# A change to a kernel

A Trainium2 kernel in raw Bass. Each change is traced through the code before it is run; then its result is given, and at the end why.

## The inputs

From the reference program:

~~~python
kernel_name = 'mk_seq_preln_d1_jaxref_r4_6cd3c4'
_drawn_inputs = setup_inputs
def setup_inputs(seed: int=0):
    np.random.seed(seed)
    _w = jnp.asarray
    def _L0_attn_setup():
        import jax, jax.numpy as jnp
        import numpy as np
        D_MODEL = 512
        N_QUERY = 4
        N_HEAD = 8
        D_HEAD = D_MODEL // (N_QUERY * N_HEAD)
        D_KV = D_HEAD * N_HEAD
        BATCH, SEQ = (2, 512)
        key = jax.random.key(seed)
        ks = jax.random.split(key, 5)
        w_scale = 1.0 / np.sqrt(D_MODEL).astype(np.float32)
        x = jax.random.normal(ks[0], (BATCH, SEQ, D_MODEL), jnp.float32)
        Wq = jax.random.normal(ks[1], (D_MODEL, D_MODEL), jnp.float32) * w_scale
        Wk = jax.random.normal(ks[2], (D_KV, D_MODEL), jnp.float32) * w_scale
        Wv = jax.random.normal(ks[3], (D_KV, D_MODEL), jnp.float32) * w_scale
        memory = jax.random.normal(ks[4], (D_KV, D_KV), jnp.float32) * 0.02
        memory_norm = jnp.ones((D_KV, 1), jnp.float32)
        memory_weight = jnp.ones((1,), jnp.float32)
        return dict(x=x, Wq=Wq, Wk=Wk, Wv=Wv, memory=memory, memory_norm=memory_norm, memory_weight=memory_weight)
    _L0_attn_in = _L0_attn_setup()
    def _L0_ffn_setup():
        import jax, jax.numpy as jnp
        import numpy as np
        _FP8_DTYPE = jnp.float8_e4m3fn
        _FP8_MAX = 448.0
        key = jax.random.key(seed)
        k_x, k_w = jax.random.split(key)
        B, S, IN, OUT = (2, 2048, 512, 512)
        x = jax.random.normal(k_x, (B, S, IN), dtype=jnp.float32)
        w_f32 = jax.random.normal(k_w, (OUT, IN), dtype=jnp.float32) * 0.02
        weight = w_f32.astype(_FP8_DTYPE)
        weight_scale = jnp.asarray(1.5, dtype=jnp.float32)
        input_scale = jnp.asarray(0.75, dtype=jnp.bfloat16)
        return {'x': x, 'weight': weight, 'weight_scale': weight_scale, 'input_scale': input_scale}
    _L0_ffn_in = _L0_ffn_setup()
    _d = {'L0_attn_x': _L0_attn_in['x'], 'L0_attn_Wq': _L0_attn_in['Wq'], 'L0_attn_Wk': _L0_attn_in['Wk'], 'L0_attn_Wv': _L0_attn_in['Wv'], 'L0_attn_memory': _L0_attn_in['memory'], 'L0_attn_memory_norm': _L0_attn_in['memory_norm'], 'L0_attn_memory_weight': _L0_attn_in['memory_weight'], 'L0_ffn_weight': _L0_ffn_in['weight'], 'L0_ffn_weight_scale': _L0_ffn_in['weight_scale'], 'L0_ffn_input_scale': _L0_ffn_in['input_scale']}
    _x0 = _d['L0_attn_x']
    _d['L0_attn_x'] = jax.random.normal(jax.random.fold_in(jax.random.key(seed), 1), (2, 2048, 512), dtype=_x0.dtype)
    del _x0
    return _d
def setup_inputs(seed=0):
    import zlib
    import numpy as np
    out = dict(_drawn_inputs(seed))
    spreads = {'L0_attn_memory_norm': (1.0, 0.2)}
    factors = {'L0_attn_Wk': 2.805, 'L0_attn_Wv': 2.705}
    for name, (base, spread) in spreads.items():
        noise = np.random.default_rng([zlib.crc32(name.encode()), seed]).standard_normal(out[name].shape)
        drawn = base * np.exp(spread * noise) if base else spread * noise
        out[name] = jnp.asarray(drawn.astype(out[name].dtype))
    for name, factor in factors.items():
        out[name] = (out[name] * factor).astype(out[name].dtype)
    return out
~~~

## The kernel

This version passes the check below. Parts that the changes do not touch are left out, as marked.

~~~python
from contextlib import ExitStack
import concourse.bass as bass
import numpy as np
from concourse import mybir
from concourse.alu_op_type import AluOpType as ALU
F32 = mybir.dt.float32
BF16 = mybir.dt.bfloat16
I32 = mybir.dt.int32
U8 = mybir.dt.uint8
ACT = mybir.ActivationFunctionType
AX = mybir.AxisListType
MAX_OVER_PARTITIONS = bass.bass_isa.ReduceOp.max
P = 128
BATCH, SEQ, DM = 2, 2048, 512
HEADS, QG, DH = 8, 4, 16
KV = HEADS * DH
CH = 512
CPB = SEQ // CH
NG = BATCH * CPB
TPC = CH // P
KT = DM // P
NT = NG * TPC
ST = SEQ // P
VW = 32
SPLIT = 3
Q_PART = (0, 0, 0, 1, 1, 2)
# ... lines 27 to 32 stand in the diff
FP8_MAX = 448.0
ONE_FREE, TWO_FREE, THREE_FREE = 1, 2, 3
# ... lines 35 to 42 left out
GUARD_LIMIT = 130.0 / (SCALE * GUARD_MARGIN)
# ... lines 44 to 55 stand in the diff
        def sem(name):
            return ctx.enter_context(nc.semaphore(name))
        ps = ctx.enter_context(nc.psum_tensor("ps", [P, 8, 512], F32))
        resid = sb("resid", [P, NT, DM], F32)
# ... lines 60 to 65 left out
        k_sum = sb("k_sum", [P, NG], F32)
# ... lines 67 to 72 left out
        q_st = sb("q_st", [P, 2, QG * CH], BF16)
        k_st = sb("k_st", [P, 2, SEQ], BF16)
# ... lines 75 to 80 left out
        xnT = pool[:, 0:4096].rearrange("p (a k s) -> p a k s", a=2, k=KT)
        xn = pool[:, 4096:6144].rearrange("p (t d) -> p t d", t=TPC)
        wqT = sb("wqT", [P, KT, DM], F32)
        wkT = sb("wkT", [P, KT, KV], F32)
        wvT = sb("wvT", [P, KT, KV], F32)
        mem_aug = sb("mem_aug", [P, KV + 1], F32)
# ... lines 87 to 97 stand in the diff
        w_val = sb("w_val", [P, KT, DM], BF16)
# ... lines 99 to 102 left out
        moments = sb("moments", [P, 2, TPC, 2], F32)
# ... lines 104 to 110 stand in the diff
        widest = sb("widest", [P, 1], F32)
        guard_rest = sb("guard_rest", [P, BATCH], F32)
        guard_parts = sb("guard_parts", [P, BATCH, SPLIT], F32)
        guard_bf = sb("guard_bf", [P, BATCH, SPLIT], BF16)
        ones_row = sb("ones_row", [P, CH], BF16)
        guard_rows = sb("guard_rows", [P, SPLIT, CH], BF16)
        wide = sb("wide", [P, 1], I32)
        row_max = sb("row_max", [P, QG * TPC], F32)
        gm_space = w_val[:, :, :].rearrange("p k o -> p (k o)")[0:QG * TPC, :]
# ... lines 120 to 133 stand in the diff
        last_ffn_tp = [ps[:, i, 0:CH // 2].bitcast(BF16) for i in range(2)]
        last_ffn = [ps[:, 2 + t, :] for t in range(TPC)]
# ... lines 136 to 154 left out
        xn_ready = sem("xn_ready")
# ... lines 156 to 170 stand in the diff
        v_tile_ready = sem("v_tile_ready")
        v_stored = [sem(f"v_stored{i}") for i in range(2)]
        am_ready = sem("am_ready")
        am_used = sem("am_used")
        n2_used = sem("n2_used")
        rnorm_ready = sem("rnorm_ready")
# ... lines 177 to 186 left out
        gm_loaded = sem("gm_loaded")
# ... lines 188 to 193 left out
        operands_loaded = [sem(f"operands_loaded{i}") for i in range(2)]
# ... lines 195 to 197 left out
        acc_read = sem("acc_read")
# ... lines 199 to 213 left out
        def _(sp):
            def load_x(c, par):
# ... lines 216 to 222 stand in the diff
            sp.sem_inc(gm_stored, 16)
# ... lines 224 to 226 left out
            def store_parts(c, it, last):
                for par in range(2):
                    if not last:
# ... lines 230 to 247 stand in the diff
                    if last and par == 0:
                        store_guard(0)
            def store_guard(b):
                sp.wait_ge(guard_rows_ready, (b + 1) * SPLIT)
# ... lines 252 to 256 left out
            def prefetch(o):
                if o < 2:
                    load_qk(o, 0, o, o, operands_loaded[o])
                elif o == 2:
                    sp.wait_ge(guard_stored, 16 * CPB * SPLIT)
                    for h in range(2):
                        load_guard(h, h, operands_loaded[h])
                elif o == 3:
                    for h in range(2):
                        load_v(0, h, h)
# ... lines 267 to 279 stand in the diff
            def v_src(b4, h):
                return v_aug[bass.ds(b4, CPB), h, :, :].rearrange("c p w -> p c w")
            def load_guard(n, par, done):
                sp.dma_start(q_st[ROWS:AUG, par, :], guard[bass.ds(n, 1), :, :].rearrange("a i s -> (a i) s"))\
                    .then_inc(done, 16)
            with sp.Fori(0, NG // 2 - 1) as it:
                store_parts(2 * it, it, False)
# ... lines 287 to 293 stand in the diff
            sp.wait_ge(wide_ready, 1)
# ... lines 295 to 301 stand in the diff
                        sp.wait_ge(gm_stored, 16 * n + 16)
                        load_qk(n, g, h, 0, gm_loaded)
                        sp.wait_ge(gm_split, n + 1)
                        sp.dma_start(guard[bass.ds(n, 1), :, :].rearrange("a i (u p) -> u (a i) p", p=P),
                                     gm_parts[:, :, :]).then_inc(gm_stored, 16)
                sp.wait_ge(gm_stored, 16 * (NG * HEADS + 1))
# ... lines 308 to 314 stand in the diff
                sp.wait_ge(pv_done, (n - 1) * ST)
# ... lines 316 to 321 stand in the diff
                sp.wait_ge(y_ready, (g + 1) * TPC + ONE_FREE)
                sp.dma_start(out_tiles[:, bass.ds(g * TPC, TPC), :], y_out[:, :, :]).then_inc(y_stored, 16)
            for h in range(HEADS):
# ... lines 325 to 331 left out
            for t in range(TPC):
                sp.wait_ge(y_ready, (NG - 1) * TPC + t + 1 + ONE_FREE)
                sp.dma_start(out_tiles[:, NT - TPC + t, :], y_out[:, t, :]).then_inc(y_stored, 16)
            sp.wait_ge(y_stored, 16 * (NG + TPC))
        @block.gpsimd
        def _(pool_e):
# ... lines 338 to 371 left out
            def chunk(c, par, last, first_guard=False):
                for o in range(QG + 1):
                    if o == 2 and not last:
                        pool_e.wait_ge(sq_ready, c * (QG + 1) + o)
                        rstd_of(c + 1, 1 - par)
                        pool_e.wait_ge(rstd_ready, c + 2)
                    i = c * (QG + 1) + o
                    slot = (par * (QG + 1) + o) % 2
                    if o == 3 and first_guard:
                        pool_e.wait_ge(sq_ready, i)
                        bound_roots(0)
                        pool_e.wait_ge(bound_root, 1)
                    pool_e.wait_ge(part1_ready, i + 1)
                    pool_e.wait_ge(n2_ready, i)
                    pool_e.tensor_tensor(sq[:, slot, :], parts[:, o, 0, :], parts[:, o, 0, :], ALU.mult)\
                        .then_inc(sq_ready, 1)
# ... lines 388 to 401 left out
            with pool_e.Fori(0, NG) as g:
                pool_e.wait_ge(f_moments, g + 1)
                pool_e.tensor_tensor(var_eps[:, :], moments[:, 0, :, 1], eps[:, :], ALU.add).then_inc(f_eps, 1)
# ... lines 405 to 408 left out
        def _(act):
            act.dma_start(resid[:, 0:TPC, :], x_tiles[:, 0:TPC, :]).then_inc(x_loaded[0], 16)
# ... lines 411 to 415 left out
            act.dma_start(s_raw[:, :], input_scale.partition_broadcast(P)).then_inc(small_loaded, 16)
# ... lines 417 to 424 stand in the diff
            act.activation(e_neg, mem_w, ACT.Exp, scale=-1.0).then_inc(e_neg_ready, 1)
            for j in range(KT + 2):
                act.wait_ge(w_turned, j + 1)
                if j < KT:
                    dst = wqT[:, j, :]
                else:
                    dst = (wkT, wvT)[j - KT][:, :, :].rearrange("p k o -> p (k o)")
                src = ps[:, j, :]
                act.activation(dst, src, ACT.Copy).then_inc(w_copied, 1)
            def copy_xnT(c, par, ks, first=False):
                if not first:
                    act.wait_ge(v_proj_ready, c)
# ... lines 437 to 465 stand in the diff
                act.activation(v_tiles[:, par, :, :, 0:DH], vp.rearrange("p (t h d) -> p h t d", t=TPC, h=HEADS),
                               ACT.Copy, scale=w_dot).then_inc(v_tile_ready, 1)
# ... lines 468 to 478 stand in the diff
                    j, q = divmod(strips[0], QG)
                    act.wait_ge(scores_ready, pair * (2 * UNITS) + v + 1)
                    act.activation(probs[:, j % PTILES, q * CH:(q + len(strips)) * CH],
                                   sc[v % SLOTS][:, 0:len(strips), :].rearrange("p a b -> p (a b)"), ACT.Exp,
                                   scale=SCALE).then_inc(probs_ready, 1)
# ... lines 484 to 488 left out
        def _(pe):
            pe.sem_inc(v_proj_ready, ONE_FREE)
            pe.wait_ge(consts_set, 6)
            pe.wait_ge(wq_loaded, 16)
            for j in range(KT + 2):
                if j == KT:
                    pe.wait_ge(wkv_loaded, 32)
                for a in range(KT):
                    src = wq_raw[:, a, j * P:j * P + P] if j < KT else wkv_raw[:, j - KT, a * P:a * P + P]
# ... lines 498 to 506 left out
            def norms(c, par, o):
                i = c * (QG + 1) + o
                pe.wait_ge(sq_ready, i + 1)
# ... lines 510 to 545 stand in the diff
                if first_guard:
                    pe.wait_ge(bound_in, 2)
                for t in range(TPC):
                    for k in range(KT):
                        last = pe.matmul(vp[:, t * P:t * P + P], xnT[:, par, k, t * P:t * P + P], wvT[:, k, :],
                                         start=(k == 0), stop=(k == KT - 1))
                last.then_inc(v_proj_ready, 1)
                norms(c, par, QG)
                if not last_chunk:
                    turn_xn(c + 1, range(KT // 2, KT))
            pe.wait_ge(w_copied, 2)
# ... lines 557 to 577 stand in the diff
                            last = pe.matmul(ps[:, c4, :], q_st[0:ROWS, 0, u * P:u * P + P],
                                             k_st[0:ROWS, 0, c4 * CH:c4 * CH + CH], start=True, stop=True)
# ... lines 580 to 586 stand in the diff
                    j, q = divmod(strip, QG)
                    for c in range(P // VW):
                        keys = j * P + c * VW
                        last = pe.matmul(sc[u % SLOTS][VW * c:VW * c + VW, x, :], k_st[0:AUG, par, keys:keys + VW],
# ... lines 591 to 600 left out
            def ffn_turn(tile):
                pe.wait_ge(xq_ready, tile + 1)
                pe.wait_ge(y_ready, tile + ONE_FREE)
# ... lines 604 to 609 left out
            def ffn_product(tile, k):
                if k == 0:
                    pe.wait_ge(xqT_ready, tile + 1)
                for c in range(P // VW):
                    last = pe.matmul(ffn_ps[VW * c:VW * c + VW, :], xqT[:, k, VW * c:VW * c + VW], wT_ffn[:, k, :],
# ... lines 615 to 627 stand in the diff
                    pe.wait_ge(dec, 8)
                    pe.wait_ge(acc_read, 1 + TWO_FREE)
# ... lines 630 to 632 left out
                last.then_inc(wf_turned, 1)
# ... lines 634 to 647 stand in the diff
                                    pe.wait_ge(y_ready, ffn + ONE_FREE)
# ... lines 649 to 657 stand in the diff
                            if u == FFN_TURN_AT:
                                pe.wait_ge(acc_read, n + TWO_FREE)
# ... lines 660 to 684 left out
            for t in range(0, TPC, 2):
                last_ffn_turn(t)
                last_ffn_turn(t + 1)
                last_ffn_product(t)
# ... lines 689 to 696 stand in the diff
            dve.sem_inc(gm_scores_used, ONE_FREE)
            dve.sem_inc(y_ready, ONE_FREE)
# ... lines 699 to 719 left out
            dve.tensor_scalar(one_plus, e_neg, 1.0, None, ALU.add).then_inc(scal, 1)
            dve.wait_ge(scal, 1)
            dve.reciprocal(w_mem, one_plus).then_inc(scal, 1)
            dve.wait_ge(scal, 2)
            dve.tensor_scalar(w_dot, w_mem, -1.0, 1.0, ALU.mult, ALU.add).then_inc(scal, 1)
            dve.tensor_scalar(mem_aug[:, 0:KV], mem_aug[:, 0:KV], w_mem, None, ALU.mult).then_inc(scal, 1)
            dve.tensor_copy(s_col, s_raw[:, :]).then_inc(scal, 1)
# ... lines 727 to 753 stand in the diff
                chunks, step = slice(b * CPB, (b + 1) * CPB), b * GUARD_STEPS
                dve.tensor_reduce(k_total[:, b:b + 1], k_sum[:, chunks], AX.X, ALU.add).then_inc(gd, 1)
                dve.tensor_reduce(bound[:, 0, b:b + 1], norm2[:, chunks, 0:QG], AX.XY, ALU.max).then_inc(gd, 1)
                dve.tensor_reduce(bound[:, 1, b:b + 1], norm2[:, chunks, QG], AX.X, ALU.max).then_inc(gd, 1)
                dve.wait_ge(gd, step + 1)
                dve.scalar_tensor_tensor(k_mean_sq[:, b:b + 1], k_total[:, b:b + 1], 1.0 / SEQ ** 2, k_total[:, b:b + 1],
                                         ALU.mult, ALU.mult).then_inc(k_mean_ready, 1)
                dve.wait_ge(gd, step + 3)
                dve.tensor_tensor(bound[:, 2, b:b + 1], bound[:, 0, b:b + 1], bound[:, 1, b:b + 1], ALU.mult).then_inc(bound_in, 1)
            def guard_products(b):
                dve.wait_ge(k_mean_norm, b + 1)
                dve.tensor_tensor(bound[:, 3, b:b + 1], bound[:, 0, b:b + 1], k_norm[b], ALU.mult).then_inc(bound_in, 1)
            def guard_value(b):
# ... lines 767 to 776 left out
                dve.tensor_tensor(guard_rest[:, b:b + 1], bound[:, 8, b:b + 1], guard_bf[:, b, 0:1], ALU.subtract).then_inc(gd, 1)
# ... lines 778 to 780 left out
                dve.tensor_tensor(guard_bf[:, b, 2:3], guard_rest[:, b:b + 1], guard_bf[:, b, 1:2], ALU.subtract).then_inc(gd, 1)
                dve.wait_ge(gd, step + 6)
                dve.tensor_copy(guard_parts[:, b, :], guard_bf[:, b, :]).then_inc(gd, 1)
            def fill_guard_rows(b):
# ... lines 785 to 787 left out
                else:
                    dve.wait_ge(guard_stored, 16 * CPB * SPLIT)
# ... lines 790 to 815 stand in the diff
                        elif o == 1:
                            guard_products(0)
                        elif o == 3:
                            guard_value(0)
# ... lines 820 to 839 stand in the diff
            dve.wait_ge(bound_all, 1)
            dve.tensor_reduce(widest[:, :], range_all[:, :], AX.X, ALU.max).then_inc(gd, 1)
# ... lines 842 to 846 left out
            with dve.If(bound_too_wide):
                with dve.Fori(0, NG * HEADS) as n:
                    for u in range(QG * TPC):
                        dve.wait_ge(gm_scores, n * (QG * TPC) + u + 1)
                        dve.tensor_reduce(row_max[:, u:u + 1], ps[:, 0:CPB, :], AX.XY, ALU.max).then_inc(gm_scores_used, 1)
                    dve.wait_ge(gm_turned, n + 1)
                    turned = ps[0:QG * TPC, 6, 0:P]
                    dve.tensor_scalar(gm_parts[:, 0, :], turned, -1.0, None, ALU.mult).then_inc(gm_step, 1)
# ... lines 855 to 859 left out
                    dve.wait_ge(gm_step, n * 3 + 3)
# ... lines 861 to 875 stand in the diff
            dve.wait_ge(dec, 1)
            dve.tensor_scalar(sign, mag, 128.0, 128.0, ALU.is_ge, ALU.mult).then_inc(dec, 1)
            dve.wait_ge(dec, 2)
            dve.tensor_tensor(mag, mag, sign, ALU.subtract).then_inc(dec, 1)
            dve.wait_ge(dec, 3)
            dve.tensor_scalar(mag.bitcast(I32), mag, 960.0, 2.0 ** 20, ALU.add, ALU.mult).then_inc(dec, 1)
            dve.wait_ge(dec, 4)
            dve.tensor_scalar(twice, mag, 2.0, -2.0 ** -6, ALU.mult, ALU.add).then_inc(dec, 1)
            dve.wait_ge(dec, 5)
            dve.tensor_tensor(mag, mag, twice, ALU.min).then_inc(dec, 1)
            dve.tensor_scalar(sign, sign, -2.0 / 128.0, 1.0, ALU.mult, ALU.add).then_inc(dec, 1)
            dve.wait_ge(dec, 7)
            dve.tensor_tensor(w_val[:, :, :], mag, sign, ALU.mult).then_inc(dec, 1)
# ... lines 889 to 944 left out
            def round_last_chunk(t0):
                g = NG - 1
                for stage in range(6):
                    for t in (t0, t0 + 1):
                        done = 5 * t0 + 2 * stage + t - t0
# ... lines 950 to 959 left out
                        elif stage == 3:
                            op = dve.tensor_scalar(big, big, 2.0 ** -6, 1.5 * 2.0 ** 20, ALU.max, ALU.mult)
                        elif stage == 4:
                            op = dve.tensor_tensor(x_s, x_s, big, ALU.add)
# ... lines 964 to 978 stand in the diff
                    add_head(g * HEADS + 2 * hp + 1, 1, g, 2 * hp + 1)
# ... lines 980 to 988 left out
def kernel(L0_attn_x, L0_attn_Wq, L0_attn_Wk, L0_attn_Wv, L0_attn_memory, L0_attn_memory_norm, L0_attn_memory_weight,
# ... lines 990 to 1008 left out
    q_aug = nc.dram_tensor("q_aug", (NG * HEADS, ROWS, QG * CH), BF16, kind="Internal").ap()
    k_aug = nc.dram_tensor("k_aug", (NG * HEADS, ROWS, CH), BF16, kind="Internal").ap()
# ... lines 1011 to 1015 left out
~~~

## The check

Each version is built for the chip and then run in the instruction-level simulator with its race detector on. The run must end, and the outputs must be finite and agree with the reference within bounds. A version can fail by a data race, a semaphore race, a deadlock, NaN or inf, wrong values, a read of memory that it has not written, or a refusal by the build. The simulator fills memory that was never written with NaN and refuses most reads of bytes that still belong to an earlier tile.

## Change 1, to the kernel above

~~~diff
--- before.py
+++ after.py
@@ -27,6 +27,8 @@
 K_PART = (0, 1, 2, 0, 1, 0)
 TERMS = len(Q_PART)
 ROWS = TERMS * DH
+QK_LOADS = TERMS + SPLIT
+HEAD_LOADS = QK_LOADS + 2
 AUG = ROWS + SPLIT
 SCALE = DH ** -0.5
 LN_EPS = 1e-5
@@ -44,12 +46,13 @@
 GUARD_OFFSET = 3.0 / SCALE
 FFN_TURN_AT = 9
 FFN_PRODUCT_AT = tuple(range(15, 15 + 4 * KT, 4))
-MEMORY_AT = 2
+MEMORY_AT = (11, 27)
 W_TURN_AT = 2 * ST - 4 * KT
 def attention_ffn(nc, x, Wq, Wk, Wv, memory, memory_norm, memory_weight, weight, weight_scale, input_scale, out,
                   q_aug, k_aug, v_aug, guard):
     x_tiles = x.rearrange("(t p) d -> p t d", p=P)
     out_tiles = out.rearrange("(t p) d -> p t d", p=P)
+    sigma_kept = nc.dram_tensor("sigma_kept", (NG * QG, P, CH), F32, kind="Internal").ap()
     with ExitStack() as ctx:
         def sb(name, shape, dt):
             return ctx.enter_context(nc.sbuf_tensor(name, shape, dt))
@@ -87,11 +90,12 @@
         parts = sb("parts", [P, QG + 1, SPLIT, CH], BF16)
         sq = sb("sq", [P, 2, CH], BF16)
         v_tiles = sb("v_tiles", [P, 2, HEADS, TPC, VW], F32)
-        work = sb("work", [P, 10, CH], F32)
-        p32, r32, neg, epos, relu = (work[:, 2 * i:2 * i + 2, :] for i in range(5))
+        work = sb("work", [P, 8, CH], F32)
+        neg, epos = work[:, 0:2, :], work[:, 2:4, :]
         y_out = sb("y_out", [P, TPC, DM], F32)
         wq_raw = y_out
         sigma = y_out
+        sigma_st = wqT[:, 0, :]
         wkv_raw = sb("wkv_raw", [P, 2, DM], F32)
         xq = wkv_raw[:, :, :].bitcast(BF16).rearrange("p a (b d) -> p (a b) d", b=2)
         w8 = sb("w8", [P, KT, DM], mybir.dt.float8e4)
@@ -104,7 +108,7 @@
         var_eps = sb("var_eps", [P, TPC], F32)
         rstd = sb("rstd", [P, 2, TPC], F32)
         rstd_s = sb("rstd_s", [P, TPC], F32)
-        rnorm = sb("rnorm", [P, 2, 2], F32)
+        rnorm = sb("rnorm", [P, 2], F32)
         norm2 = sb("norm2", [P, NG, QG + 1], F32)
         bound = sb("bound", [P, 9, BATCH], F32)
         range_all = sb("range_all", [P, BATCH], F32)
@@ -120,14 +124,13 @@
         gm_rest = gm_space[:, 0:2 * P].bitcast(F32)
         gm_parts = gm_space[:, 2 * P:2 * P + SPLIT * P].rearrange("p (i s) -> p i s", i=SPLIT)
         tp = [ps[:, i, :] for i in (0, 1)]
-        pj = [ps[:, i, :] for i in (2, 3)]
+        pj = [ps[:, i, :] for i in (2, 3, 5, 6)]
         vp = ps[:, 4, :]
-        am = ps[:, 5:7, 0:2 * (KV + 1)].rearrange("p a (b c) -> p a b c", b=2)
         n2 = ps[:, 7, :]
         k_norm = (vp[:, 0:1], n2[:, 0:1])
-        last_am = ps[:, 7, 0:2 * (KV + 1)].rearrange("p (b c) -> p b c", b=2)
         sc = [ps[:, UNIT * i:UNIT * i + UNIT, :] for i in range(SLOTS)]
         acc = [ps[:, i, :] for i in (6, 7)]
+        am = acc[1][:, 0:2 * (KV + 1)].rearrange("p (b c) -> p b c", b=2)
         ffn_ps = acc[0]
         ffn_turned = acc[0].rearrange("p (k s) -> p k s", k=KT)
         ffn_tp = acc[0][:, 0:CH // 2].bitcast(BF16)
@@ -156,15 +159,16 @@
         tp_ready = sem("tp_ready")
         xnT_ready = sem("xnT_ready")
         proj_ready = sem("proj_ready")
-        p32_ready = sem("p32_ready")
         part1_ready = sem("part1_ready")
         rest_ready = sem("rest_ready")
         part2_ready = sem("part2_ready")
         part3_ready = sem("part3_ready")
         parts_stored = [sem(f"parts_stored{i}") for i in range(QG + 1)]
-        pj_read = sem("pj_read")
+        neg_ready = sem("neg_ready")
         epos_ready = sem("epos_ready")
         sigma_ready = sem("sigma_ready")
+        sigma_stored = [sem(f"sigma_stored{i}") for i in range(QG)]
+        sigma_loaded = sem("sigma_loaded")
         sq_ready = sem("sq_ready")
         n2_ready = sem("n2_ready")
         v_proj_ready = sem("v_proj_ready")
@@ -216,7 +220,9 @@
                 sp.dma_start(resid[:, bass.ds(c * TPC, TPC), :], x_tiles[:, bass.ds(c * TPC, TPC), :])\
                     .then_inc(x_loaded[par], 16)
             for o in range(QG + 1):
-                sp.sem_inc(parts_stored[o], 16 * TERMS)
+                sp.sem_inc(parts_stored[o], 16 * SPLIT)
+            for q in range(QG):
+                sp.sem_inc(sigma_stored[q], 16)
             for par in range(2):
                 sp.sem_inc(v_stored[par], 16)
             sp.sem_inc(y_stored, 16)
@@ -230,18 +236,20 @@
                         sp.wait_ge(x_loaded[par], 16 * it + 16)
                         load_x(c + par + 2, par)
                     for o in range(QG + 1):
+                        if o < QG:
+                            sp.wait_ge(sigma_ready, (c + par) * QG + o + 1)
+                            sp.dma_start(sigma_kept[bass.ds((c + par) * QG + o, 1), :, :].rearrange("a p s -> (a p) s"),
+                                         sigma[:, o, :]).then_inc(sigma_stored[o], 16)
                         sp.wait_ge(part3_ready, (c + par) * (QG + 1) + o + 1)
                         if last and par == 1:
                             prefetch(o)
-                        for r in range(TERMS):
-                            rows = slice(r * DH, r * DH + DH)
+                        for i in range(SPLIT):
+                            rows = slice(i * DH, i * DH + DH)
                             if o < QG:
                                 dst = q_aug[bass.ds((c + par) * HEADS, HEADS), rows, o * CH:o * CH + CH]
-                                src = parts[:, o, Q_PART[r], :]
                             else:
                                 dst = k_aug[bass.ds((c + par) * HEADS, HEADS), rows, :]
-                                src = parts[:, o, K_PART[r], :]
-                            sp.dma_start(dst, src).then_inc(parts_stored[o], 16)
+                            sp.dma_start(dst, parts[:, o, i, :]).then_inc(parts_stored[o], 16)
                     sp.wait_ge(v_tile_ready, c + par + 1 + ONE_FREE)
                     sp.dma_start(v_dst(c + par), v_tiles[:, par, :, :, :].rearrange("p h t w -> p h (t w)"))\
                         .then_inc(v_stored[par], 16)
@@ -267,13 +275,21 @@
             def v_dst(c):
                 return v_aug[bass.ds(c, 1), :, :, :].rearrange("a h p w -> p (a h) w")
             def load_qk(n, g, h, par, done):
-                sp.dma_start(q_st[0:ROWS, par, :], q_aug[bass.ds(n, 1), :, :].rearrange("a r s -> (a r) s"))\
-                    .then_inc(done, 16)
+                for r in range(TERMS):
+                    sp.dma_start(q_st[r * DH:r * DH + DH, par, :],
+                                 q_aug[bass.ds(n, 1), Q_PART[r] * DH:Q_PART[r] * DH + DH, :].rearrange("a r s -> (a r) s"))\
+                        .then_inc(done, 16)
                 b4 = (g // CPB) * CPB
-                sp.dma_start(k_st[0:ROWS, par, :].rearrange("r (c s) -> r c s", c=CPB), k_src(b4, h)).then_inc(done, 16)
-            def k_src(b4, h):
-                return k_aug[bass.ds(b4 * HEADS, CPB * HEADS), :, :]\
+                first = 0
+                for rows in (SPLIT * DH, 2 * DH, DH):
+                    sp.dma_start(k_st[first:first + rows, par, :].rearrange("r (c s) -> r c s", c=CPB), k_src(b4, h, rows))\
+                        .then_inc(done, 16)
+                    first += rows
+            def k_src(b4, h, rows):
+                return k_aug[bass.ds(b4 * HEADS, CPB * HEADS), 0:rows, :]\
                     .rearrange("(c h) r s -> h r c s", c=CPB)[h, :, :, :]
+            def load_sigma(i):
+                sp.dma_start(sigma_st, sigma_kept[bass.ds(i, 1), :, :].rearrange("a p s -> (a p) s")).then_inc(sigma_loaded, 16)
             def load_v(g, h, par):
                 sp.dma_start(v_st[:, par, :, :].rearrange("p (c t) w -> p c (t w)", c=CPB), v_src((g // CPB) * CPB, h))\
                     .then_inc(operands_loaded[par], 16)
@@ -287,7 +303,10 @@
             store_parts(NG - 2, NG // 2 - 1, True)
             store_guard(1)
             for o in range(QG + 1):
-                sp.wait_ge(parts_stored[o], 16 * TERMS * (NG + 1))
+                sp.wait_ge(parts_stored[o], 16 * SPLIT * (NG + 1))
+            for q in range(QG):
+                sp.wait_ge(sigma_stored[q], 16 * (NG + 1))
+            load_sigma(0)
             for par in range(2):
                 sp.wait_ge(v_stored[par], 16 * (NG // 2 + 1))
             sp.wait_ge(guard_stored, 16 * NG * SPLIT)
@@ -295,7 +314,7 @@
             bound_too_wide = sp.value_load(wide[0:1, 0:1], min_val=0, max_val=1)
             with sp.If(bound_too_wide):
                 for par in range(2):
-                    sp.wait_ge(operands_loaded[par], 64)
+                    sp.wait_ge(operands_loaded[par], 16 * HEAD_LOADS)
                 with sp.Fori(0, NG) as g:
                     for h in range(HEADS):
                         n = g * HEADS + h
@@ -308,7 +327,7 @@
                 load_qk(0, 0, 0, 0, gm_loaded)
                 for h in range(2):
                     load_guard(h, h, gm_loaded)
-                sp.wait_ge(gm_loaded, 32 * (NG * HEADS + 2))
+                sp.wait_ge(gm_loaded, 16 * QK_LOADS * (NG * HEADS + 1) + 32)
             def load_block(g, h):
                 n = g * HEADS + h
                 par = h % 2
@@ -316,6 +335,8 @@
                 load_qk(n, g, h, par, operands_loaded[par])
                 load_v(g, h, par)
                 load_guard(n, par, operands_loaded[par])
+                if par == 0:
+                    load_sigma(g * QG + h // 2)
             for h in range(2, HEADS):
                 load_block(0, h)
             def store_chunk(g):
@@ -417,8 +438,6 @@
             act.dma_start(mem_aug[:, 0:KV], memory).then_inc(small_loaded, 16)
             act.dma_start(mem_aug[:, KV:KV + 1], memory_norm).then_inc(small_loaded, 16)
             act.sem_inc(xnT_ready, TWO_FREE)
-            act.sem_inc(p32_ready, TWO_FREE)
-            act.sem_inc(pj_read, ONE_FREE)
             act.sem_inc(v_tile_ready, ONE_FREE)
             act.sem_inc(probs_ready, THREE_FREE)
             act.wait_ge(small_loaded, 80)
@@ -437,29 +456,33 @@
                 for k in ks:
                     act.wait_ge(tp_ready, c * KT + k + 1)
                     act.activation(xnT[:, par, k, :], tp[k % 2], ACT.Copy).then_inc(xnT_ready, 1)
-            def exp_neg(c, par, o):
-                act.wait_ge(pj_read, c * QG + o + 1 + ONE_FREE)
+            def first_part(c, o):
+                i = c * (QG + 1) + o
+                act.wait_ge(proj_ready, i + 1)
+                act.wait_ge(parts_stored[o], 16 * SPLIT * (c + 1))
+                act.activation(parts[:, o, 0, :], pj[i % len(pj)], ACT.Copy).then_inc(part1_ready, 1)
+            def exp_neg(c, o):
+                i = c * QG + o
+                act.activation(neg[:, o % 2, :], pj[(c * (QG + 1) + o) % len(pj)], ACT.Relu, scale=-1.0).then_inc(neg_ready, 1)
+                if i >= 2:
+                    act.wait_ge(sigma_ready, i - 1)
+                act.wait_ge(neg_ready, i + 1)
                 act.activation(epos[:, o % 2, :], neg[:, o % 2, :], ACT.Exp, scale=-1.0).then_inc(epos_ready, 1)
-            def second_part(c, par, o):
-                act.wait_ge(rest_ready, c * (QG + 1) + o + 1 + TWO_FREE)
-                act.activation(parts[:, o, 1, :], r32[:, (par * (QG + 1) + o) % 2, :], ACT.Copy).then_inc(part2_ready, 1)
-            def chunk(c, par, last):
+            def second_part(c, o):
+                i = c * (QG + 1) + o
+                act.wait_ge(rest_ready, i + 1)
+                act.activation(parts[:, o, 1, :], pj[i % len(pj)], ACT.Copy).then_inc(part2_ready, 1)
+            def chunk(c, par):
+                last = c == NG - 1
                 for o in range(QG + 1):
-                    i = c * (QG + 1) + o
-                    slot = (par * (QG + 1) + o) % 2
-                    act.wait_ge(proj_ready, i + 1)
-                    act.wait_ge(rest_ready, i + 1)
-                    act.activation(p32[:, slot, :], pj[slot], ACT.Copy).then_inc(p32_ready, 1)
+                    first_part(c, o)
                     if o < QG:
-                        act.wait_ge(sigma_ready, c * QG + o + 1)
-                        act.activation(relu[:, o % 2, :], pj[slot], ACT.Relu)
-                        act.activation(neg[:, o % 2, :], pj[slot], ACT.Relu, scale=-1.0).then_inc(pj_read, 1)
-                    if o < QG:
-                        exp_neg(c, par, o)
-                        second_part(c, par, o)
+                        exp_neg(c, o)
+                    if o > 0:
+                        second_part(c, o - 1)
                 if not last:
                     copy_xnT(c + 1, 1 - par, range(KT // 2))
-                second_part(c, par, QG)
+                second_part(c, QG)
                 act.wait_ge(v_proj_ready, c + 1 + ONE_FREE)
                 act.wait_ge(v_stored[par], (c - par) * 8 + 16)
                 act.wait_ge(scal, 4)
@@ -468,11 +491,8 @@
                 if not last:
                     copy_xnT(c + 1, 1 - par, range(KT // 2, KT))
             copy_xnT(0, 0, range(KT), first=True)
-            with act.Fori(0, NG // 2 - 1) as it:
-                chunk(2 * it, 0, False)
-                chunk(2 * it + 1, 1, False)
-            chunk(NG - 2, 0, False)
-            chunk(NG - 1, 1, True)
+            for c in range(NG):
+                chunk(c, c % 2)
             with act.Fori(0, NG * HEADS // 2) as pair:
                 for v in range(2 * UNITS):
                     strips = UNIT_STRIPS[v % UNITS]
@@ -510,36 +530,26 @@
                 pe.wait_ge(n2_used, i + 1)
                 pe.matmul(n2, head_ones[:, :], sq[:, (par * (QG + 1) + o) % 2, :], start=True, stop=True)\
                     .then_inc(n2_ready, 1)
-            def memory_products(c, q):
-                pe.wait_ge(sigma_ready, c * QG + q + 1 + TWO_FREE)
-                pe.wait_ge(am_used, c * QG + q + ONE_FREE)
-                for t in range(TPC):
-                    last = pe.matmul(am[:, t // 2, t % 2, :], sigma[:, q, t * P:t * P + P], mem_aug[:, :],
-                                     start=True, stop=True)
-                last.then_inc(am_ready, 1)
             def mean_key_norm(b):
                 pe.wait_ge(k_mean_ready, b + 1)
                 pe.matmul(k_norm[b], head_ones[:, :], k_mean_sq[:, b:b + 1], start=True, stop=True).then_inc(k_mean_norm, 1)
-            def chunk(c, par, first_chunk=False, first_guard=False, last_chunk=False):
+            def chunk(c, par, first_guard=False):
+                last_chunk = c == NG - 1
                 for o in range(QG + 1):
-                    if o == 1:
-                        pe.wait_ge(p32_ready, c * (QG + 1) + TWO_FREE)
-                    else:
-                        pe.wait_ge(pj_read, c * QG + max(o - 1, 0) + ONE_FREE)
+                    i = c * (QG + 1) + o
+                    if i >= len(pj):
+                        pe.wait_ge(part3_ready, i - len(pj) + 1)
                     for k in range(KT):
                         if o == 0:
                             pe.wait_ge(xnT_ready, c * KT + k + 1 + TWO_FREE)
                         w = wqT[:, k, o * P:o * P + P] if o < QG else wkT[:, k, :]
-                        last = pe.matmul(pj[(par * (QG + 1) + o) % 2], w, xnT[:, par, k, :],
-                                         start=(k == 0), stop=(k == KT - 1))
+                        last = pe.matmul(pj[i % len(pj)], w, xnT[:, par, k, :], start=(k == 0), stop=(k == KT - 1))
                     last.then_inc(proj_ready, 1)
                     if o >= 1:
                         norms(c, par, o - 1)
                     if first_guard and o == 1:
                         pe.wait_ge(v_tile_ready, c + 1)
                         mean_key_norm(0)
-                    if not first_chunk and o < QG:
-                        memory_products(c - 1, o)
                 if not last_chunk:
                     turn_xn(c + 1, range(KT // 2))
                 pe.wait_ge(v_tile_ready, c + 1)
@@ -557,21 +567,15 @@
             turn_xn(0, range(KT))
             pe.wait_ge(w_copied, KT + 2)
             pe.wait_ge(scal, 4)
-            chunk(0, 0, first_chunk=True)
-            chunk(1, 1)
-            with pe.Fori(1, NG // 2 - 1) as it:
-                chunk(2 * it, 0)
-                chunk(2 * it + 1, 1)
-            chunk(NG - 2, 0, first_guard=True)
-            chunk(NG - 1, 1, last_chunk=True)
+            for c in range(NG):
+                chunk(c, c % 2, first_guard=c == NG - 2)
             mean_key_norm(1)
-            pe.wait_ge(am_used, (NG - 1) * QG + ONE_FREE)
             pe.wait_ge(v_tile_ready, NG + ONE_FREE)
             pe.wait_ge(wide_ready, 1)
             bound_too_wide = pe.value_load(wide[0:1, 0:1], min_val=0, max_val=1)
             with pe.If(bound_too_wide):
                 with pe.Fori(0, NG * HEADS) as n:
-                    pe.wait_ge(gm_loaded, n * 32 + 32)
+                    pe.wait_ge(gm_loaded, n * (16 * QK_LOADS) + 16 * QK_LOADS)
                     for u in range(QG * TPC):
                         pe.wait_ge(gm_scores_used, n * (QG * TPC) + u + ONE_FREE)
                         for c4 in range(CPB):
@@ -580,7 +584,7 @@
                         last.then_inc(gm_scores, 1)
                     pe.wait_ge(gm_scores_used, n * (QG * TPC) + QG * TPC + ONE_FREE)
                     pe.transpose(ps[0:QG * TPC, 6, 0:P], row_max[:, :], ident[:, :]).then_inc(gm_turned, 1)
-                pe.wait_ge(gm_loaded, 32 * (NG * HEADS + 2))
+                pe.wait_ge(gm_loaded, 16 * QK_LOADS * (NG * HEADS + 1) + 32)
             def scores(n, par, u):
                 pe.wait_ge(probs_ready, n * UNITS + u - SLOTS + 1 + THREE_FREE)
                 for x, strip in enumerate(UNIT_STRIPS[u]):
@@ -615,13 +619,17 @@
                                      start=(k == 0), stop=(k == KT - 1))
                 if k == KT - 1:
                     last.then_inc(ffn_ready, 1)
-            def last_memory_products(i):
-                q, half_q = divmod(i, 2)
-                pe.wait_ge(sigma_ready, NG * QG + TWO_FREE)
-                pe.wait_ge(am_used, (NG - 1) * QG + i + ONE_FREE)
+            def memory_products(i, half_q):
+                if half_q == 0:
+                    pe.wait_ge(sigma_loaded, i * 16 + 16)
+                    pe.wait_ge(acc_read, i * 2 + TWO_FREE)
+                else:
+                    pe.wait_ge(am_used, i * 2 + 1 + ONE_FREE)
                 for t in range(2):
-                    tokens = (2 * half_q + t) * P
-                    last = pe.matmul(last_am[:, t, :], sigma[:, q, tokens:tokens + P], mem_aug[:, :], start=True, stop=True)
+                    for c in range(P // VW):
+                        tokens = (2 * half_q + t) * P + c * VW
+                        last = pe.matmul(am[VW * c:VW * c + VW, t, :], sigma_st[:, tokens:tokens + VW], mem_aug[:, :],
+                                         start=True, stop=True)
                 last.then_inc(am_ready, 1)
             def turn_ffn_weight(k):
                 if k == 0:
@@ -634,14 +642,14 @@
             def pair(n0, trip, first=False, weight_read=False, ffn=None):
                 for par in range(2):
                     n = n0 + par
-                    pe.wait_ge(operands_loaded[par], trip * 64 + 64)
+                    pe.wait_ge(operands_loaded[par], trip * (16 * HEAD_LOADS) + 16 * HEAD_LOADS)
                     for u in range(UNITS):
                         scores(n, par, u)
                         if u >= SLOTS:
                             if u == SLOTS:
                                 pe.wait_ge(acc_read, n + 1)
-                                if first and par == 1:
-                                    pe.wait_ge(am_used, (NG + 1) * QG + ONE_FREE)
+                                if par == 1:
+                                    pe.wait_ge(am_used, trip * 2 + 2 + ONE_FREE)
                                 if weight_read and par == 0:
                                     pe.wait_ge(wf_copied, KT)
                                 if ffn is not None and par == 0:
@@ -649,9 +657,8 @@
                             weigh_v(n, par, u - SLOTS)
                         elif not (first and par == 0):
                             weigh_v(n - 1, 1 - par, UNITS + u - SLOTS)
-                        if first and par == 0:
-                            if u % 2 == 0 and 0 <= u - MEMORY_AT < 4 * QG:
-                                last_memory_products((u - MEMORY_AT) // 2)
+                        if par == 0 and u in MEMORY_AT:
+                            memory_products(trip, MEMORY_AT.index(u))
                         if first and par == 1 and u in range(W_TURN_AT, W_TURN_AT + 4 * KT, 4):
                             turn_ffn_weight((u - W_TURN_AT) // 4)
                         if ffn is not None and par == 1:
@@ -689,8 +696,6 @@
                 last_ffn_product(t + 1)
         @block.vector
         def _(dve):
-            dve.sem_inc(rest_ready, TWO_FREE)
-            dve.sem_inc(sigma_ready, TWO_FREE)
             dve.sem_inc(am_used, ONE_FREE)
             dve.sem_inc(acc_read, TWO_FREE)
             dve.sem_inc(n2_used, ONE_FREE)
@@ -727,27 +732,13 @@
             dve.wait_ge(scal, 5)
             dve.reciprocal(inv_s, s_col).then_inc(scal, 1)
             dve.tensor_tensor(sw, s_col, ws_col, ALU.mult).then_inc(scal, 1)
-            def finish(c, par, o):
+            def last_part(c, o):
                 i = c * (QG + 1) + o
-                slot = (par * (QG + 1) + o) % 2
                 dve.wait_ge(part2_ready, i + 1)
-                dve.tensor_tensor(parts[:, o, 2, :], r32[:, slot, :], parts[:, o, 1, :], ALU.subtract)\
-                    .then_inc(part3_ready, 1)
-                if o < QG:
-                    dve.wait_ge(epos_ready, c * QG + o + 1)
-                    dve.scalar_tensor_tensor(sigma[:, o, :], epos[:, o % 2, :], -1.0, relu[:, o % 2, :],
-                                             ALU.add, ALU.add).then_inc(sigma_ready, 1)
-                dve.wait_ge(n2_ready, i + 1)
-                dve.tensor_reduce(norm2[:, bass.ds(c, 1), o], n2, AX.X, ALU.max).then_inc(n2_used, 1)
-            def memory_part(c, q):
-                dve.wait_ge(am_ready, c * QG + q + 1)
-                dve.reciprocal(rnorm[:, :, :], am[:, :, :, KV]).then_inc(rnorm_ready, 1)
-                dve.wait_ge(rnorm_ready, c * QG + q + 1)
-                for t in range(TPC):
-                    row = resid[:, bass.ds(c * TPC + t, 1), q * KV:q * KV + KV].rearrange("p a d -> p (a d)")
-                    last = dve.scalar_tensor_tensor(row, am[:, t // 2, t % 2, 0:KV], rnorm[:, t // 2, t % 2:t % 2 + 1], row,
-                                                    ALU.mult, ALU.add)
-                last.then_inc(am_used, 1)
+                dve.tensor_tensor(parts[:, o, 2, :], pj[i % len(pj)], parts[:, o, 1, :], ALU.subtract).then_inc(part3_ready, 1)
+            def largest_norm(c, o):
+                dve.wait_ge(n2_ready, c * (QG + 1) + o + 1)
+                dve.tensor_reduce(norm2[:, c:c + 1, o], n2, AX.X, ALU.max).then_inc(n2_used, 1)
             GUARD_STEPS = 10
             def guard_sums(b):
                 dve.wait_ge(n2_used, (b + 1) * CPB * (QG + 1) + ONE_FREE)
@@ -790,26 +781,26 @@
                 for i in range(SPLIT):
                     dve.tensor_scalar(guard_rows[:, i, :], ones_row[:, :], guard_parts[:, b, i:i + 1], None, ALU.mult)\
                         .then_inc(guard_rows_ready, 1)
-            def chunk(c, par, first_chunk=False, first_guard=False, last_chunk=False):
+            def chunk(c, par, first_guard=False):
+                last_chunk = c == NG - 1
                 for o in range(QG + 1):
                     i = c * (QG + 1) + o
-                    slot = (par * (QG + 1) + o) % 2
+                    here = pj[i % len(pj)]
+                    if o < QG:
+                        dve.wait_ge(epos_ready, c * QG + o + 1)
+                        dve.wait_ge(sigma_stored[o], 16 * (c + 1))
+                        dve.scalar_tensor_tensor(sigma[:, o, :], epos[:, o % 2, :], -1.0, here, ALU.add, ALU.max)\
+                            .then_inc(sigma_ready, 1)
+                    dve.wait_ge(part1_ready, i + 1)
+                    if o == QG:
+                        dve.tensor_reduce(k_sum[:, c:c + 1], here, AX.X, ALU.add)
+                    dve.tensor_tensor(here, here, parts[:, o, 0, :], ALU.subtract).then_inc(rest_ready, 1)
+                    if o >= 1:
+                        last_part(c, o - 1)
+                        largest_norm(c, o - 1)
                     if o == 1 and not last_chunk:
                         dve.wait_ge(stats_ready, c + 2)
-                    dve.wait_ge(p32_ready, i + 1 + TWO_FREE)
-                    dve.wait_ge(parts_stored[o], (c + 1) * (16 * TERMS))
-                    dve.tensor_copy(parts[:, o, 0, :], p32[:, slot, :]).then_inc(part1_ready, 1)
-                    if o == 1 and not last_chunk:
                         mean_and_variance(1 - par)
-                    if o == QG:
-                        dve.tensor_reduce(k_sum[:, bass.ds(c, 1)], p32[:, slot, :], AX.X, ALU.add)
-                    dve.wait_ge(part1_ready, i + 1)
-                    dve.tensor_tensor(r32[:, slot, :], p32[:, slot, :], parts[:, o, 0, :], ALU.subtract)\
-                        .then_inc(rest_ready, 1)
-                    if o >= 1:
-                        finish(c, par, o - 1)
-                    if not first_chunk and o < QG:
-                        memory_part(c - 1, o)
                     if first_guard:
                         if o == 0:
                             guard_sums(0)
@@ -820,20 +811,15 @@
                             fill_guard_rows(0)
                     if o == 2 and not last_chunk:
                         normalise(c + 1, 1 - par)
-                if not (first_guard or last_chunk):
+                last_part(c, QG)
+                largest_norm(c, QG)
+                if c + 2 < NG:
                     dve.wait_ge(x_loaded[par], (c - par) * 8 + 32)
-                finish(c, par, QG)
-                if not (first_guard or last_chunk):
                     statistics(c + 2)
             dve.wait_ge(x_loaded[1], 16)
             statistics(1)
-            chunk(0, 0, first_chunk=True)
-            chunk(1, 1)
-            with dve.Fori(1, NG // 2 - 1) as it:
-                chunk(2 * it, 0)
-                chunk(2 * it + 1, 1)
-            chunk(NG - 2, 0, first_guard=True)
-            chunk(NG - 1, 1, last_chunk=True)
+            for c in range(NG):
+                chunk(c, c % 2, first_guard=c == NG - 2)
             guard_sums(1)
             guard_products(1)
             guard_value(1)
@@ -861,15 +847,7 @@
                     dve.tensor_tensor(gm_parts[:, 2, :], gm_rest[:, :], gm_parts[:, 1, :], ALU.subtract).then_inc(gm_split, 1)
                 dve.wait_ge(gm_stored, 16 * (NG * HEADS + 1))
             for q in range(QG):
-                for half_q in range(2):
-                    k = (NG - 1) * QG + 2 * q + half_q
-                    dve.wait_ge(am_ready, k + 1)
-                    dve.reciprocal(rnorm[:, 0, :], last_am[:, :, KV]).then_inc(rnorm_ready, 1)
-                    dve.wait_ge(rnorm_ready, k + 1)
-                    for t in range(2):
-                        row = resid[:, NT - TPC + 2 * half_q + t, q * KV:q * KV + KV]
-                        last = dve.scalar_tensor_tensor(row, last_am[:, t, 0:KV], rnorm[:, 0, t:t + 1], row, ALU.mult, ALU.add)
-                    last.then_inc(am_used, 1)
+                dve.wait_ge(sigma_stored[q], 16 * (NG + 1))
             dve.wait_ge(w8_loaded, 16)
             mag, sign, twice = work[:, 0:4, :], work[:, 4:8, :], y_out[:, :, :]
             dve.tensor_copy(mag, w8[:, :, :].bitcast(U8)).then_inc(dec, 1)
@@ -964,15 +942,28 @@
                         else:
                             op = dve.tensor_tensor(xq[:, t, :], x_s, big, ALU.subtract)
                         op.then_inc(xq_ready if stage == 5 else last_step, 1)
+            def add_memory(g, q):
+                for half_q in range(2):
+                    i = (g * QG + q) * 2 + half_q
+                    dve.wait_ge(am_ready, i + 1)
+                    dve.reciprocal(rnorm[:, :], am[:, :, KV]).then_inc(rnorm_ready, 1)
+                    dve.wait_ge(rnorm_ready, i + 1)
+                    for t in range(2):
+                        row = resid[:, bass.ds(g * TPC + 2 * half_q + t, 1), bass.ds(q * KV, KV)].rearrange("p a d -> p (a d)")
+                        last = dve.scalar_tensor_tensor(row, am[:, t, 0:KV], rnorm[:, t:t + 1], row, ALU.mult, ALU.add)
+                    last.then_inc(am_used, 1)
+            add_memory(0, 0)
             add_head(0, 0, 0, 0)
             copy_ffn_weight()
             add_head(1, 1, 0, 1)
             with dve.Fori(1, HEADS // 2) as hp:
+                add_memory(0, hp)
                 for par in range(2):
                     add_head(2 * hp + par, par, 0, 2 * hp + par)
             with dve.Fori(1, NG) as g:
                 round_to_float8(g - 1)
                 with dve.Fori(0, HEADS // 2) as hp:
+                    add_memory(g, hp)
                     next_ffn_tile(g - 1, hp)
                     add_head(g * HEADS + 2 * hp, 0, g, 2 * hp)
                     ffn_out(g - 1, hp)
~~~

### Trace

1. Hunks in order.
- Constants: `QK_LOADS` = 9, `HEAD_LOADS` = 11, `MEMORY_AT` = (11, 27).
- New DRAM `sigma_kept` [32,128,512]; `work` 10→8 rows; `sigma_st = wqT[:, 0, :]`; `rnorm` [P,2].
- `pj` becomes banks 2, 3, 5, 6; `am` moves into `acc[1]` (bank 7).
- `p32_ready` and `pj_read` go; `neg_ready`, `sigma_stored[4]` and `sigma_loaded` come.
- SP: 3 part stores per `o`, a sigma store, 9 DMAs in `load_qk`, `load_sigma`, rescaled waits.
- ACT: parts 0 and 1 and `neg` are read from `pj`; chunks unrolled.
- PE: projection gated by `part3_ready`; memory products move into `pair`.
- DVE: sigma and residual taken from `pj` in place; `add_memory` enters the attention loops.

2. Do ACT, DVE and PE meet on one `pj` bank? Take i=0, bank 2.
- ACT reads in `first_part` and the Relu; the Exp waits `neg_ready` ≥ 1.
- DVE waits `epos_ready` ≥ 1 and `part1_ready` ≥ 1, then writes `here`.
- ACT `second_part` waits `rest_ready` ≥ 1; DVE `last_part` waits `part2_ready` ≥ 1.
- PE rewrites bank 2 at i=4 after `part3_ready` ≥ 1; i=39 uses bank 6 after ≥ 36.
- For o=4 ACT's only early read is covered by `part1_ready`.
Bank 5 first holds turned weights, released by `w_copied` ≥ 6. Scores (banks 2, 3, 5) and `acc[0]` (bank 6) reuse these banks after `wide_ready`, which DVE produces after its last chunk.

3. DVE neighbours. The sigma instruction and the `k_sum` reduce read `here`; the next instruction, `tensor_tensor(here, here, parts[:, o, 0, :], subtract)`, overwrites it with no wait on them. This is write-after-read within one queue. The Trainium skill, "PSUM — Partial Sum Buffer", states that the VectorE queue is strict FIFO, and "VectorE: DVE Perf Modes" names read-after-write as the same-engine hazard; neither input of the subtract comes from the preceding instruction. This stays the least guarded new access. Each instruction has one PSUM tensor input, and the PSUM write is fp32.

4. Sigma values. For x>0, `epos` = 1 and max(0, x) = x. For x<0, max(eˣ−1, x) = eˣ−1. That equals the old `epos − 1 + relu`.

5. SBUF reuse in the first phase.
- `epos[o%2]`: ACT waits `sigma_ready` ≥ i−1, the sigma of i−2, same slot since o%2 = i%2.
- `neg[o%2]`: last read by the Exp of i−2, ahead of the Relu of i−1 that ACT waited for through `neg_ready`.
- `parts[:, o, 0]`: `parts_stored[o]` starts at 48; chunk c waits 48(c+1), the end value 432 matches 16·3·9. Pool's read of chunk c−1 precedes `sq_ready`, which PE's `norms` waited for before projection i.
- `sigma[:, o]`: `sigma_stored[o]` starts at 16, chunk c waits 16(c+1). The decode overwrites `y_out` only after 144.

6. Cycle in a chunk? ACT at o needs `proj_ready`, sigma i−2 and rest o−1. DVE at o needs `epos` o, part 2 of o−1 and `n2_ready` of o−1. PE `norms(o−1)` needs `sq` and `largest_norm(o−2)`. `mean_and_variance` now follows `largest_norm(c,0)`, which needs only `sq(0)`; Pool asks for the moments at o=2. `second_part(c,4)` follows `copy_xnT` of k=0,1, which PE turns before `norms(c,4)`. All edges point backwards. `c + 2 < NG` excludes c=6,7 as the old flags did.

7. Operand loads. Only rows 0:48 of `q_aug` and `k_aug` are written now. Q reads rows 0:16 three times, 16:32 twice, 32:48 once. K reads 0:48, 0:32 and 0:16 into partitions 0, 48 and 80, giving parts (0,1,2,0,1,0) = `K_PART`. No row ≥ 48 is read. Per head 9+1+1 = 11 DMAs = 176, so PE waits 176 at trip 0 and 5632 at trip 31. The guarded branch needs 144(n+1), then 9+2 more DMAs: 144·65+32 = 9392, as written. The Trainium skill does not say what the largest semaphore value is. The prefetch of heads 0 and 1 follows `part3_ready` of chunk 7, downstream of ACT's `parts_stored` waits for batch 0.

8. `sigma_st`. `load_sigma(0)` overwrites `wqT[:,0]` after `parts_stored[3]` ≥ 432, downstream of the last Q projection, and after all `sigma_stored` ≥ 144, so `sigma_kept` is fully written. For n=2, `load_block` waits `pv_done` ≥ 16. With `SLOTS` 3 (inferred from `THREE_FREE` and six score banks; the definition is left out), head 0 ends at u=2 of head 1, after the products at u=11 and 27. Matmuls complete in program order, per the Trainium skill, "TensorE: Matmul & The Clock Gate". One load is in flight at a time, so `sigma_loaded` ≥ 16(i+1) has one meaning. The index g·4+h//2 equals `trip`.

9. Bank 7 as `am`.
- Trip 0: `acc_read` ≥ 2 holds at once; `n2` and `k_norm[1]` were read before `wide_ready`.
- Trip 5: head 9 finishes in bank 7 at u=2; `acc_read` ≥ 12 means ten heads read, head 9 included.
- Half 1 waits `am_used` ≥ 12 = 1 + 11 halves. Head 11 starts at `am_used` ≥ 13, both halves consumed.
- Trip 31 needs 64, 64 and 65, all reachable.
Every product has `start=True, stop=True`; 258 fp32 columns fit the bank and outputs start at partitions 0/32/64/96.

10. Cycle in attention? DVE runs the odd head of the previous trip, then `add_memory`, `next_ffn_tile`, the even head and `ffn_out`. PE before u=27 of par 0 needs `acc_read`, `y_ready` of the earlier tile, `wf_copied` and half 0, all earlier in DVE's order. `xq_ready` is needed only at par 1. All four `add_memory(g−1, q)` precede `round_to_float8(g−1)`.

11. `resid`. `add_memory` reads rows behind its own `rnorm_ready` wait, which trails the earlier head's writes. The following even `add_head` may touch the same columns; its body is left out, as are the definitions of `wT_ffn` and the scratch of `round_to_float8`.

12. No printed line gives a certain fault: counts, banks, row ranges and values agree. The possible ones, in order met, are a refusal over larger semaphore values or more register-addressed DMAs, the unwaited overwrite of `here` in step 3, and `add_head` behind half 1. The riskiest new cross-engine access is `am` in bank 7, closed by `pe.wait_ge(acc_read, i * 2 + TWO_FREE)` and `pe.wait_ge(am_used, trip * 2 + 2 + ONE_FREE)`. The version is expected to pass.

Verdict before the run: it passes the check (chance of passing: 66 in 100).

### Result

The version passed the check. It also gave the right result on a Trainium2 chip.

## Why change 1 passed

A near version failed with a data race:

~~~text
PsumBankConflict: PSUM bank conflict (core 0): Activation READ(ps) and the earlier DVE READ(ps) both use PSUM bank 2, partitions 0-31, and nothing orders them: the earlier instruction is DVE instruction #46 and engine Activation is only synchronized with DVE instructions through #37.
Prior Instruction I-5921 : DVE TensorReduce wait:S[proj_ready]>=5 out=[dt.float32@k_sum_set:[[8, 128], [1, 1]]] in=[dt.float32@ps_set+1024:[[4096, 128], [1, 512]]] op=AluOpType.add axis=AxisListType.X 
[cut]
~~~

From that version to this one:

~~~diff
--- before.py
+++ after.py
@@ -792,8 +792,7 @@
                         dve.scalar_tensor_tensor(sigma[:, o, :], epos[:, o % 2, :], -1.0, here, ALU.add, ALU.max)\
                             .then_inc(sigma_ready, 1)
-                    else:
-                        dve.wait_ge(proj_ready, i + 1)
+                    dve.wait_ge(part1_ready, i + 1)
+                    if o == QG:
                         dve.tensor_reduce(k_sum[:, c:c + 1], here, AX.X, ALU.add)
-                    dve.wait_ge(part1_ready, i + 1)
                     dve.tensor_tensor(here, here, parts[:, o, 0, :], ALU.subtract).then_inc(rest_ready, 1)
                     if o >= 1:
~~~

The exposed place is the K projection, `o == QG`. The change gives each `pj` bank two readers. Before it, only ACT read `pj` and `k_sum` was reduced from SBUF `p32`.

For `o < QG`, DVE first waits on `epos_ready`, which follows ACT's early reads. At `o == QG` that wait is skipped, so only `dve.wait_ge(part1_ready, i + 1)` puts `dve.tensor_reduce(k_sum[:, c:c + 1], here, ...)` after ACT's copy in `first_part`. ACT's next read, `second_part`, waits on `rest_ready`, which the subtract queued after the reduce raises.

The near version gated the reduce on `proj_ready` alone. For c = 0, i = 4 and `pj[4 % 4]` is bank 2. This matches the message's `proj_ready>=5`, `ps_set+1024` (2·512) and `k_sum_set`. The ACT instruction is not printed. It is likely `first_part`, which the same count releases.

The deciding rule comes from the Trainium skill, "PSUM — Partial Sum Buffer": two engines on one bank and quadrant at once collide, read against read included, and colliding reads return wrong data. The message agrees with it. The near version on a chip: not run. This version gave the right result on a chip.

The trace in hindsight. Step 2 decided it: "For o=4 ACT's only early read is covered by `part1_ready`". It never stated that two reads collide, and step 12 named `am` as riskiest although the near version broke on `pj`.

Step 6 is false in "needs only `sq(0)`". `norms(c, par, 0)` also waits on `n2_used` ≥ 5c + 1 and is issued after projection o = 1. No cycle results.

Step 8 guessed `SLOTS`. Steps 6 (`rstd_of`), 9, 10 and 11 rested on left-out lines.

The result settles the three doubts of step 12: no refusal came, and no race was reported on the overwrite of `here` or on `add_head`.

To carry over. When a change lets ACT and DVE both read a PSUM bank directly, check each branch of the loop for a wait between the two readers, especially the branch that skips the usual chain of waits. A shared wait on the matmul's semaphore does not order them, and read against read collides.
